# A change to a kernel

A Trainium2 kernel in raw Bass. Each change is traced through the code before it is run; then its result is given, and at the end why.

## The inputs

From the reference program:

~~~python
kernel_name = 'mk_cond_resid_d1_seqx_r2_0a40cd'
_drawn_inputs = setup_inputs
def setup_inputs(seed: int=0):
    np.random.seed(seed)
    _w = jnp.asarray
    def _rec_inputs():
        import jax
        import jax.numpy as jnp
        _rk = jax.random.key(seed)
        x = -0.000125 + 0.9999 * jax.random.normal(jax.random.fold_in(_rk, 1), (8, 512, 512), jnp.float32)
        _lenS = 512 - jax.random.randint(jax.random.fold_in(_rk, 7), (8,), 0, max(1, 512 // 4) + 1, jnp.int32)
        _lenS2 = 512 - jax.random.randint(jax.random.fold_in(_rk, 8), (8,), 0, max(1, 512 // 4) + 1, jnp.int32)
        cond_1024 = -0.00493535 + 1.00056 * jax.random.normal(jax.random.fold_in(_rk, 11), (8, 512), jnp.float32)
        return (x, cond_1024)
    x, cond_1024 = _rec_inputs()
    def _L0_cond_setup():
        import jax, jax.numpy as jnp
        import numpy as np
        INPUT_DIM = 512
        LATENT_DIM = 512
        key = jax.random.key(seed)
        ks = jax.random.split(key, 8)
        B, T = (64, 256)
        concat_dim = INPUT_DIM + LATENT_DIM
        s = lambda fan_in: 1.0 / np.sqrt(fan_in)
        return {'x': jax.random.normal(ks[0], (B, T, INPUT_DIM), dtype=jnp.float32), 'h0': jax.random.normal(ks[1], (B, LATENT_DIM), dtype=jnp.float32), 'w_W': jax.random.uniform(ks[2], (concat_dim, 2 * LATENT_DIM), jnp.float32, -s(concat_dim), s(concat_dim)), 'w_b': jax.random.uniform(ks[3], (2 * LATENT_DIM,), jnp.float32, -s(concat_dim), s(concat_dim)), 'wx_W': jax.random.uniform(ks[4], (INPUT_DIM, LATENT_DIM), jnp.float32, -s(INPUT_DIM), s(INPUT_DIM)), 'wx_b': jax.random.uniform(ks[5], (LATENT_DIM,), jnp.float32, -s(INPUT_DIM), s(INPUT_DIM)), 'wh_W': jax.random.uniform(ks[6], (LATENT_DIM, LATENT_DIM), jnp.float32, -s(LATENT_DIM), s(LATENT_DIM)), 'wh_b': jax.random.uniform(ks[7], (LATENT_DIM,), jnp.float32, -s(LATENT_DIM), s(LATENT_DIM))}
    _L0_cond_all = _L0_cond_setup()
    _L0_cond_in = {k: v for k, v in _L0_cond_all.items() if k in ('w_W', 'w_b', 'wx_W', 'wx_b', 'wh_W', 'wh_b')}
    del _L0_cond_all
    return {'x': x, 'cond_1024': cond_1024, 'L0_cond_w_W': _L0_cond_in['w_W'], 'L0_cond_w_b': _L0_cond_in['w_b'], 'L0_cond_wx_W': _L0_cond_in['wx_W'], 'L0_cond_wx_b': _L0_cond_in['wx_b'], 'L0_cond_wh_W': _L0_cond_in['wh_W'], 'L0_cond_wh_b': _L0_cond_in['wh_b']}
def setup_inputs(seed=0):
    import zlib
    import numpy as np
    out = dict(_drawn_inputs(seed))
    spreads = {}
    factors = {'L0_cond_w_b': 25.789, 'L0_cond_wx_b': 2.765, 'L0_cond_wh_b': 5.617}
    for name, (base, spread) in spreads.items():
        noise = np.random.default_rng([zlib.crc32(name.encode()), seed]).standard_normal(out[name].shape)
        drawn = base * np.exp(spread * noise) if base else spread * noise
        out[name] = jnp.asarray(drawn.astype(out[name].dtype))
    for name, factor in factors.items():
        out[name] = (out[name] * factor).astype(out[name].dtype)
    return out
~~~

## The kernel

This version passes the check below.

~~~python
import concourse.bass as bass
from concourse import mybir
from contextlib import ExitStack
F32 = mybir.dt.float32
ALU = mybir.AluOpType
ACT = mybir.ActivationFunctionType
P = 128
Q = 32
def build(nc, x, h0, w_h, w_x, b_x, b_h, out):
    KC, T, B = x.shape[1], x.shape[2], x.shape[3]
    GATES = 3
    R, M, Z = range(GATES)
    HALVES = 2
    HC = KC // HALVES
    HB = HC * B
    STEPS = 16
    BLOCKS = T // STEPS
    TOK = STEPS * B
    UNITS = HALVES * GATES * HC
    Y_HALF = STEPS // 2
    S = STEPS - 1
    TILES = P // Q
    COLS = GATES * P
    x_list = [(u, k) for u in range(UNITS) for k in range(KC)]
    X_FROM = [-(-len(x_list) * s // (STEPS - 1)) for s in range(STEPS)] + [len(x_list)]
    X_PLAN = [x_list[X_FROM[s]:X_FROM[s + 1]] for s in range(STEPS)]
    X_ENDS = [[u for u, k in plan if k == KC - 1] for plan in X_PLAN]
    RM_A = (0, P, 0)
    RMZ_B = (P, P + P // 2, 1)
    Z_A = (2 * P + P // 2, P // 2, 2)
    GROUP_BANKS = 3
    WX_PARTS = 6
    PAIR = 2
    TRI = 3
    REGION = HB * TRI
    HALF = REGION + 2
    ctx = ExitStack()
    with ctx:
        def sb(name, shape, dt=F32):
            return ctx.enter_context(nc.sbuf_tensor(name, shape, dt))
        def sem(name):
            return ctx.enter_context(nc.semaphore(name))
        def halves(name):
            return [sem(f"{name}{o}") for o in range(HALVES)]
        x_sb = sb("x_sb", [P, KC, T * B])
        wx = sb("wx", [P, UNITS, KC, P])
        wh = sb("wh", [P, KC, TILES, COLS])
        bias_x = sb("bias_x", [P, UNITS])
        bias_h = sb("bias_h", [P, KC])
        xg = sb("xg", [P, 2, STEPS, UNITS, B])
        h_0 = sb("h_0", [P, KC, B])
        h = sb("h", [P, STEPS, HALVES, HALF])
        y = sb("y", [P, KC, STEPS, B])
        turned = sb("turned", [P, HALVES, GATES, HC, Q])
        add = sb("add", [P, 2, HALVES, GATES, HB, PAIR])
        pre_r = sb("pre_r", [P, HALVES, HB])
        pre_z = sb("pre_z", [P, HALVES, HB])
        m_by = sb("m_by", [P, HALVES, HB, PAIR])
        m_pre = sb("m_pre", [P, HALVES, HB, PAIR])
        h_by = sb("h_by", [P, HALVES, HB, TRI])
        warm = sb("warm", [P, KC])
        ps = ctx.enter_context(nc.psum_tensor("ps", [P, 8, 512], F32))
        X_BANK = 4
        def h_of(s, k):
            o, ci = divmod(k, HC)
            at = 1 + TRI * B * ci + 1
            return h[:, s, o, at:at + TRI * (B - 1) + 1:TRI]
        def product_of(o, g):
            return turned[:, o, g, :, 0:B]
        def x_of(par, o, g):
            return add[:, par, o, g, :, 1].rearrange("p (c b) -> p c b", b=B)
        bias_loaded = sem("bias_loaded")
        h0_loaded = sem("h0_loaded")
        wh_loaded = sem("wh_loaded")
        wx_loaded = [sem(f"wx_loaded{i}") for i in range(WX_PARTS)]
        x0_loaded = sem("x0_loaded")
        x_loaded = sem("x_loaded")
        y_stored = sem("y_stored")
        start_h = sem("start_h")
        ps_cleared = sem("ps_cleared")
        constants = sem("constants")
        rm_a_done = sem("rm_a_done")
        z_a_done = sem("z_a_done")
        rmz_b_done = sem("rmz_b_done")
        rm_a_turned = sem("rm_a_turned")
        z_a_turned = sem("z_a_turned")
        rmz_b_turned = sem("rmz_b_turned")
        x_product = sem("x_product")
        r_summed = halves("r_summed")
        z_summed = halves("z_summed")
        r_ready = halves("r_ready")
        z_ready = halves("z_ready")
        m_pre_ready = halves("m_pre_ready")
        tanh_ready = halves("tanh_ready")
        h_ready = halves("h_ready")
        x_placed = sem("x_placed")
        hm_ready = halves("hm_ready")
        xg_ready = sem("xg_ready")
        xg_turned = sem("xg_turned")
        y_added = sem("y_added")
        block = ctx.enter_context(nc.Block())
        def held(eng, value):
            return value if isinstance(value, int) else eng.snap(value)
        @block.sync
        def _(sp):
            sp.sem_inc(y_stored, 16)
            x_flat = x.rearrange("p c t b -> p c (t b)")
            out_flat = out.rearrange("p c t b -> p c (t b)")
            sp.dma_start(x_sb[:, :, 0:TOK], x_flat[:, :, 0:TOK]).then_inc(x0_loaded, 16)
            for i in range(WX_PARTS):
                us = slice(i * UNITS // WX_PARTS, (i + 1) * UNITS // WX_PARTS)
                sp.dma_start(wx[:, us], w_x[:, us]).then_inc(wx_loaded[i], 16)
                if i == 0:
                    sp.dma_start(bias_x[:, :], b_x).then_inc(bias_loaded, 16)
                    sp.dma_start(bias_h[:, :], b_h).then_inc(bias_loaded, 16)
                    sp.dma_start(h_0[:, :, :], h0).then_inc(h0_loaded, 16)
            for k in range(KC):
                sp.dma_start(wh[:, k], w_h[:, k]).then_inc(wh_loaded, 16)
            sp.dma_start(x_sb[:, :, TOK:2 * TOK], x_flat[:, :, TOK:2 * TOK]).then_inc(x_loaded, 16)
            with sp.Fori(2, BLOCKS) as i:
                sp.wait_ge(x_loaded, sp.snap(i * 16 - 16))
                cols = bass.ds(sp.snap(i * TOK), TOK)
                sp.dma_start(x_sb[:, :, cols], x_flat[:, :, cols]).then_inc(x_loaded, 16)
            sp.wait_ge(x_loaded, (BLOCKS - 1) * 16)
            with sp.Fori(0, BLOCKS) as i:
                sp.wait_ge(y_added, sp.snap(i * STEPS + 2 * STEPS))
                sp.dma_start(out_flat[:, :, bass.ds(sp.snap(i * TOK), TOK)],
                             y[:, :, :, :].rearrange("p c t b -> p c (t b)")).then_inc(y_stored, 16)
            sp.wait_ge(y_stored, 16 * (BLOCKS + 1))
        @block.tensor
        def _(pe):
            def x_products(plan, i_next, unit0):
                for u, k in plan:
                    if k == 0 and not (isinstance(unit0, int) and unit0 + u < 2):
                        pe.wait_ge(xg_ready, unit0 + (u - 1))
                    cols = slice(0, TOK) if isinstance(i_next, int) else bass.ds(i_next * TOK, TOK)
                    if isinstance(i_next, int) and k == 0 and u * WX_PARTS % UNITS == 0:
                        pe.wait_ge(wx_loaded[u * WX_PARTS // UNITS], 16)
                    mm = pe.matmul(ps[:, X_BANK + u % 2, 0:TOK], wx[:, u, k, :], x_sb[:, k, cols],
                                   start=(k == 0), stop=(k == KC - 1))
                    if k == KC - 1:
                        mm.then_inc(x_product, 1)
            def products(group, half, s):
                at, cols, bank = group
                for k in range(half * HC, (half + 1) * HC):
                    for j in range(TILES):
                        mm = pe.matmul(ps[Q * j:Q * j + B, bank, 0:cols], h_of(s - 1 if s else S, k),
                                       wh[:, k, j, at:at + cols], start=(k == 0), stop=(k == KC - 1),
                                       tile_position=(0, Q * j))
                return mm
            def step(t0, s):
                nxt = held(pe, t0 + (s + 1))
                pe.wait_ge(h_ready[0], nxt)
                products(RM_A, 0, s)
                products(RMZ_B, 0, s)
                pe.wait_ge(h_ready[1], nxt)
                products(RM_A, 1, s).then_inc(rm_a_done, 1)
                products(Z_A, 0, s)
                products(Z_A, 1, s).then_inc(z_a_done, 1)
                products(RMZ_B, 1, s).then_inc(rmz_b_done, 1)
            pe.wait_ge(x0_loaded, 16)
            x_products(x_list, 0, 0)
            pe.wait_ge(wh_loaded, KC * 16)
            pe.wait_ge(ps_cleared, 1)
            with nc.Fori(0, BLOCKS - 1, engines=(mybir.EngineType.PE,), hint_back_edge=True) as i:
                t0 = pe.snap(i * STEPS)
                nxt_block = pe.snap(i + 1)
                unit0 = pe.snap(i * UNITS + UNITS)
                pe.wait_ge(x_loaded, pe.snap(i * 16 + 16))
                for s in range(STEPS):
                    step(t0, s)
                    x_products(X_PLAN[s], nxt_block, unit0)
            for s in range(STEPS):
                step(STEPS * (BLOCKS - 1), s)
        @block.scalar
        def _(act):
            def empty(u, which, unit0):
                act.wait_ge(bias_loaded, 2 * 16)
                act.wait_ge(x_product, unit0 + (u + 1))
                dst = xg[:, which, :, u, :].rearrange("p a t b -> p (a t) b")
                act.activation(dst, ps[:, X_BANK + u % 2, 0:TOK].rearrange("p (t b) -> p t b", b=B),
                               ACT.Identity, bias=bias_x[:, u:u + 1]).then_inc(xg_ready, 1)
            def place_x(which, s):
                dst = add[:, s % 2].rearrange("p o g i w -> p (o g i) w")[:, :, 1]
                act.activation(dst, xg[:, which, s].rearrange("p a u b -> p (a u b)"), ACT.Copy).then_inc(x_placed, 1)
            def reset(o, nxt):
                act.wait_ge(r_summed[o], nxt)
                act.activation(m_by[:, o, :, 1], pre_r[:, o, :], ACT.Sigmoid).then_inc(r_ready[o], 1)
            def update(o, nxt):
                act.wait_ge(z_summed[o], nxt)
                act.activation(h_by[:, o, :, 2], pre_z[:, o, :], ACT.Sigmoid).then_inc(z_ready[o], 1)
            def new(o, s, nxt):
                act.wait_ge(m_pre_ready[o], nxt)
                n_twice = h[:, s - 1 if s else S, o, 1:1 + REGION].rearrange("p (i w) -> p i w", w=TRI)[:, :, 0::2]
                act.activation(n_twice, m_pre[:, o, :, 1].unsqueeze(2).to_broadcast([P, HB, 2]), ACT.Tanh)\
                    .then_inc(tanh_ready[o], 1)
            def step(t0, s, this, other, unit0, last):
                nxt = held(act, t0 + (s + 1))
                reset(0, nxt)
                update(0, nxt)
                new(0, s, nxt)
                reset(1, nxt)
                update(1, nxt)
                new(1, s, nxt)
                if not last:
                    for u in X_ENDS[s]:
                        empty(u, other, unit0)
                if s < S:
                    place_x(this, s + 1)
                elif not last:
                    act.wait_ge(xg_ready, unit0 + UNITS)
                    act.sem_inc(xg_turned, 1)
                    place_x(other, 0)
            act.wait_ge(bias_loaded, 2 * 16)
            act.activation(warm[:, :], bias_h[:, :], ACT.Sigmoid)
            for u in range(UNITS):
                empty(u, slice(0, 1), 0)
            act.wait_ge(xg_ready, UNITS)
            place_x(slice(0, 1), 0)
            with nc.Fori(0, BLOCKS - 1, engines=(mybir.EngineType.Activation,), hint_back_edge=True) as i:
                t0 = act.snap(i * STEPS)
                this = bass.ds(act.snap(i % 2), 1)
                other = bass.ds(act.snap((i + 1) % 2), 1)
                unit0 = act.snap(i * UNITS + UNITS)
                for s in range(STEPS):
                    step(t0, s, this, other, unit0, False)
            final = slice((BLOCKS - 1) % 2, (BLOCKS - 1) % 2 + 1)
            for s in range(STEPS):
                step(STEPS * (BLOCKS - 1), s, final, None, None, True)
        @block.vector
        def _(dve):
            def turn(bank, o, g0, g1):
                cols = (g1 - g0) * HC * Q
                return dve.transpose(turned[:, o, g0:g1].rearrange("p g c q -> p (g c) q"),
                                     ps[:, bank, 0:cols].rearrange("p (c q) -> p c q", q=Q))
            def sum_r(o, par, nxt):
                dve.tensor_tensor(pre_r[:, o].rearrange("p (c b) -> p c b", b=B), product_of(o, R), x_of(par, o, R),
                                  ALU.add).then_inc(r_summed[o], 1)
            def sum_z(o, par, nxt):
                dve.tensor_tensor(pre_z[:, o].rearrange("p (c b) -> p c b", b=B), product_of(o, Z), x_of(par, o, Z),
                                  ALU.add).then_inc(z_summed[o], 1)
            def mix_m(o, par, nxt):
                dve.wait_ge(r_ready[o], nxt)
                dve.wait_ge(hm_ready[o], nxt)
                dve.tensor_tensor_scan(m_pre[:, o].rearrange("p i w -> p (i w)"),
                                       m_by[:, o].rearrange("p i w -> p (i w)"),
                                       add[:, par, o, M].rearrange("p i w -> p (i w)"), 0.0, ALU.mult, ALU.add)\
                    .then_inc(m_pre_ready[o], 1)
            def mix_h(o, s, nxt):
                dve.wait_ge(tanh_ready[o], nxt)
                dve.wait_ge(z_ready[o], nxt)
                dve.tensor_tensor_scan(h[:, s, o, 0:REGION], h_by[:, o].rearrange("p i w -> p (i w)"),
                                       h[:, s - 1 if s else S, o, 1:1 + REGION], 0.0, ALU.mult, ALU.add)\
                    .then_inc(h_ready[o], 1)
            def step(t0, i, s):
                nxt = held(dve, t0 + (s + 1))
                par = s % 2
                if s % Y_HALF == 0:
                    dve.wait_ge(y_added, held(dve, t0 + (s + Y_HALF)))
                dve.wait_ge(rm_a_done, nxt)
                turn(0, 0, R, Z).then_inc(rm_a_turned, 1)
                dve.wait_ge(rm_a_turned, nxt)
                dve.wait_ge(x_placed, nxt)
                sum_r(0, par, nxt)
                dve.wait_ge(z_a_done, nxt)
                turn(2, 0, Z, GATES).then_inc(z_a_turned, 1)
                mix_m(0, par, nxt)
                dve.wait_ge(z_a_turned, nxt)
                sum_z(0, par, nxt)
                dve.wait_ge(rmz_b_done, nxt)
                turn(1, 1, R, GATES).then_inc(rmz_b_turned, 1)
                dve.wait_ge(rmz_b_turned, nxt)
                sum_r(1, par, nxt)
                mix_h(0, s, nxt)
                sum_z(1, par, nxt)
                mix_m(1, par, nxt)
                mix_h(1, s, nxt)
            dve.memset(ps[:, 0:GROUP_BANKS, :], 0.0).then_inc(ps_cleared, 1)
            dve.memset(m_by[:, :, :, :], 0.0).then_inc(constants, 1)
            dve.memset(h_by[:, :, :, :], 0.0).then_inc(constants, 1)
            dve.memset(h[:, :, :, :], 0.0).then_inc(start_h, 1)
            dve.wait_ge(constants, 2)
            dve.memset(h_by[:, :, :, 1], -1.0).then_inc(constants, 1)
            dve.wait_ge(constants, 3)
            dve.wait_ge(ps_cleared, 1)
            dve.wait_ge(h0_loaded, 16)
            dve.wait_ge(start_h, 1)
            for o in range(HALVES):
                for ci in range(HC):
                    start = dve.tensor_copy(h_of(S, HC * o + ci), h_0[:, HC * o + ci, :])
                    start.then_inc(h_ready[o] if ci == HC - 1 else start_h, 1)
            dve.wait_ge(start_h, 1 + HALVES)
            with nc.Fori(0, BLOCKS - 1, engines=(mybir.EngineType.DVE,), hint_back_edge=True) as i:
                t0 = dve.snap(i * STEPS)
                for s in range(STEPS):
                    step(t0, i, s)
            for s in range(STEPS):
                step(STEPS * (BLOCKS - 1), BLOCKS - 1, s)
        @block.gpsimd
        def _(pool):
            def hidden(o, par, nxt):
                pool.wait_ge(rmz_b_turned if o else rm_a_turned, nxt)
                pool.tensor_tensor(add[:, par, o, M, :, 0].rearrange("p (c b) -> p c b", b=B), product_of(o, M),
                                   bias_h[:, HC * o:HC * (o + 1)].unsqueeze(2).to_broadcast([P, HC, B]), ALU.add)\
                    .then_inc(hm_ready[o], 1)
            def add_x(s, t0, nxt, after):
                if s == 0:
                    pool.wait_ge(y_stored, held(pool, t0 + 16))
                pool.wait_ge(h_ready[0], after)
                pool.wait_ge(h_ready[1], after)
                at = s * B
                cols = slice(t0 * B + at, t0 * B + at + B) if isinstance(t0, int) else bass.ds(t0 * B + at, B)
                hs = h[:, s, :, 1:1 + REGION].rearrange("p o (c b w) -> p o c b w", b=B, w=TRI)[:, :, :, :, 1]
                pool.tensor_tensor(y[:, :, s, :].rearrange("p (o c) b -> p o c b", c=HC),
                                   x_sb[:, :, cols].rearrange("p (o c) b -> p o c b", c=HC), hs, ALU.add)\
                    .then_inc(y_added, 1)
            def step(t0, s):
                nxt = held(pool, t0 + (s + 1))
                for o in range(HALVES):
                    hidden(o, s % 2, nxt)
                add_x(s, t0, nxt, held(pool, t0 + (s + 2)))
            pool.sem_inc(y_added, STEPS)
            pool.wait_ge(bias_loaded, 2 * 16)
            pool.wait_ge(x0_loaded, 16)
            with nc.Fori(0, BLOCKS - 1, engines=(mybir.EngineType.Pool,), hint_back_edge=True) as i:
                t0 = pool.snap(i * STEPS)
                for s in range(STEPS):
                    step(t0, s)
            pool.wait_ge(x_loaded, (BLOCKS - 1) * 16)
            for s in range(STEPS):
                step(STEPS * (BLOCKS - 1), s)
def kernel(x, cond_1024, L0_cond_w_W, L0_cond_w_b, L0_cond_wx_W, L0_cond_wx_b, L0_cond_wh_W, L0_cond_wh_b):
    import numpy as np
    import concourse.bacc as bacc
    from concourse.bass_utils import run_bass_kernel_spmd
    x, cond = np.asarray(x), np.asarray(cond_1024)
    w_W, wx_W, wh_W = np.asarray(L0_cond_w_W), np.asarray(L0_cond_wx_W), np.asarray(L0_cond_wh_W)
    w_b, wx_b, wh_b = np.asarray(L0_cond_w_b), np.asarray(L0_cond_wx_b), np.asarray(L0_cond_wh_b)
    B, T, D = x.shape
    KC = D // P
    J = P // Q
    def by_partition(a, axis):
        a = np.moveaxis(a, axis, 0)
        a = a.reshape(J, KC, Q, *a.shape[1:]).swapaxes(1, 2)
        return a.reshape(P, KC, *a.shape[3:])
    def gates(rz, m):
        return [rz[..., 0:D], m, rz[..., D:2 * D]]
    rows_h = by_partition(np.stack(gates(w_W[D:], wh_W), 1), 0)
    rows_x = by_partition(np.stack(gates(w_W[:D], wx_W), 1), 0)
    to_h = rows_h.reshape(P, KC, 3, J, 2, KC // 2, Q).transpose(0, 1, 3, 2, 4, 5, 6)
    rm_a, rmz_b = to_h[:, :, :, 0:2, 0], to_h[:, :, :, :, 1]
    z_a = to_h[:, :, :, 2, 0]
    h_cols = np.concatenate([a.reshape(P, KC, J, -1) for a in (rm_a, rmz_b, z_a)], 3)
    arrays = {
        "x": np.ascontiguousarray(by_partition(x, 2).transpose(0, 1, 3, 2)),
        "h0": np.ascontiguousarray(by_partition(cond, 1)),
        "w_h": np.ascontiguousarray(h_cols),
        "w_x": np.ascontiguousarray(rows_x.reshape(P, KC, 3, J, 2, KC // 2, Q).transpose(0, 4, 2, 5, 1, 3, 6)
                                    .reshape(P, 3 * KC, KC, P)),
        "b_x": np.ascontiguousarray(by_partition(np.stack(gates(w_b, wx_b), 1), 0).reshape(P, 2, KC // 2, 3)
                                    .transpose(0, 1, 3, 2).reshape(P, 3 * KC)),
        "b_h": np.ascontiguousarray(by_partition(wh_b, 0)),
    }
    nc = bacc.Bacc("TRN2", target_bir_lowering=False, num_devices=1)
    args = {n: nc.dram_tensor(f"in_{n}", a.shape, F32, kind="ExternalInput").ap() for n, a in arrays.items()}
    out = nc.dram_tensor("out_h", (P, KC, T, B), F32, kind="ExternalOutput").ap()
    build(nc, out=out, **args)
    r = run_bass_kernel_spmd(nc, [{f"in_{n}": a for n, a in arrays.items()}], core_ids=[0])
    got = r.results[0]["out_h"]
    got = got.reshape(J, Q, KC, T, B).transpose(4, 3, 0, 2, 1)
    return np.ascontiguousarray(got.reshape(B, T, D))
~~~

## The check

Each version is built for the chip and then run in the instruction-level simulator with its race detector on. The run must end, and the outputs must be finite and agree with the reference within bounds. A version can fail by a data race, a semaphore race, a deadlock, NaN or inf, wrong values, a read of memory that it has not written, or a refusal by the build. The simulator fills memory that was never written with NaN and refuses most reads of bytes that still belong to an earlier tile.

## Change 1, to the kernel above

~~~diff
--- before.py
+++ after.py
@@ -84,7 +84,8 @@
         rmz_b_done = sem("rmz_b_done")
         rm_a_turned = sem("rm_a_turned")
         z_a_turned = sem("z_a_turned")
-        rmz_b_turned = sem("rmz_b_turned")
+        rm_b_turned = sem("rm_b_turned")
+        z_b_turned = sem("z_b_turned")
         x_product = sem("x_product")
         r_summed = halves("r_summed")
         z_summed = halves("z_summed")
@@ -98,6 +99,7 @@
         xg_ready = sem("xg_ready")
         xg_turned = sem("xg_turned")
         y_added = sem("y_added")
+        y_taken = sem("y_taken")
         block = ctx.enter_context(nc.Block())
         def held(eng, value):
             return value if isinstance(value, int) else eng.snap(value)
@@ -117,15 +119,20 @@
             for k in range(KC):
                 sp.dma_start(wh[:, k], w_h[:, k]).then_inc(wh_loaded, 16)
             sp.dma_start(x_sb[:, :, TOK:2 * TOK], x_flat[:, :, TOK:2 * TOK]).then_inc(x_loaded, 16)
-            with sp.Fori(2, BLOCKS) as i:
-                sp.wait_ge(x_loaded, sp.snap(i * 16 - 16))
-                cols = bass.ds(sp.snap(i * TOK), TOK)
-                sp.dma_start(x_sb[:, :, cols], x_flat[:, :, cols]).then_inc(x_loaded, 16)
-            sp.wait_ge(x_loaded, (BLOCKS - 1) * 16)
-            with sp.Fori(0, BLOCKS) as i:
+            def store(i):
                 sp.wait_ge(y_added, sp.snap(i * STEPS + 2 * STEPS))
+                sp.sem_inc(y_taken, 1)
                 sp.dma_start(out_flat[:, :, bass.ds(sp.snap(i * TOK), TOK)],
                              y[:, :, :, :].rearrange("p c t b -> p c (t b)")).then_inc(y_stored, 16)
+            with sp.Fori(0, BLOCKS - 2) as i:
+                sp.wait_ge(x_loaded, sp.snap(i * 16 + 16))
+                cols = bass.ds(sp.snap(i * TOK + 2 * TOK), TOK)
+                sp.dma_start(x_sb[:, :, cols], x_flat[:, :, cols]).then_inc(x_loaded, 16)
+                store(i)
+            sp.wait_ge(x_loaded, (BLOCKS - 1) * 16)
+            sp.sem_inc(x_loaded, 16)
+            with sp.Fori(BLOCKS - 2, BLOCKS) as i:
+                store(i)
             sp.wait_ge(y_stored, 16 * (BLOCKS + 1))
         @block.tensor
         def _(pe):
@@ -152,6 +159,7 @@
                 nxt = held(pe, t0 + (s + 1))
                 pe.wait_ge(h_ready[0], nxt)
                 products(RM_A, 0, s)
+                pe.wait_ge(z_b_turned, nxt)
                 products(RMZ_B, 0, s)
                 pe.wait_ge(h_ready[1], nxt)
                 products(RM_A, 1, s).then_inc(rm_a_done, 1)
@@ -162,16 +170,14 @@
             x_products(x_list, 0, 0)
             pe.wait_ge(wh_loaded, KC * 16)
             pe.wait_ge(ps_cleared, 1)
-            with nc.Fori(0, BLOCKS - 1, engines=(mybir.EngineType.PE,), hint_back_edge=True) as i:
+            with nc.Fori(0, BLOCKS, engines=(mybir.EngineType.PE,), hint_back_edge=True) as i:
                 t0 = pe.snap(i * STEPS)
-                nxt_block = pe.snap(i + 1)
+                nxt_block = pe.snap((i + 1) % BLOCKS)
                 unit0 = pe.snap(i * UNITS + UNITS)
                 pe.wait_ge(x_loaded, pe.snap(i * 16 + 16))
                 for s in range(STEPS):
                     step(t0, s)
                     x_products(X_PLAN[s], nxt_block, unit0)
-            for s in range(STEPS):
-                step(STEPS * (BLOCKS - 1), s)
         @block.scalar
         def _(act):
             def empty(u, which, unit0):
@@ -194,7 +200,7 @@
                 n_twice = h[:, s - 1 if s else S, o, 1:1 + REGION].rearrange("p (i w) -> p i w", w=TRI)[:, :, 0::2]
                 act.activation(n_twice, m_pre[:, o, :, 1].unsqueeze(2).to_broadcast([P, HB, 2]), ACT.Tanh)\
                     .then_inc(tanh_ready[o], 1)
-            def step(t0, s, this, other, unit0, last):
+            def step(t0, s, this, other, unit0):
                 nxt = held(act, t0 + (s + 1))
                 reset(0, nxt)
                 update(0, nxt)
@@ -202,12 +208,11 @@
                 reset(1, nxt)
                 update(1, nxt)
                 new(1, s, nxt)
-                if not last:
-                    for u in X_ENDS[s]:
-                        empty(u, other, unit0)
+                for u in X_ENDS[s]:
+                    empty(u, other, unit0)
                 if s < S:
                     place_x(this, s + 1)
-                elif not last:
+                else:
                     act.wait_ge(xg_ready, unit0 + UNITS)
                     act.sem_inc(xg_turned, 1)
                     place_x(other, 0)
@@ -217,22 +222,19 @@
                 empty(u, slice(0, 1), 0)
             act.wait_ge(xg_ready, UNITS)
             place_x(slice(0, 1), 0)
-            with nc.Fori(0, BLOCKS - 1, engines=(mybir.EngineType.Activation,), hint_back_edge=True) as i:
+            with nc.Fori(0, BLOCKS, engines=(mybir.EngineType.Activation,), hint_back_edge=True) as i:
                 t0 = act.snap(i * STEPS)
                 this = bass.ds(act.snap(i % 2), 1)
                 other = bass.ds(act.snap((i + 1) % 2), 1)
                 unit0 = act.snap(i * UNITS + UNITS)
                 for s in range(STEPS):
-                    step(t0, s, this, other, unit0, False)
-            final = slice((BLOCKS - 1) % 2, (BLOCKS - 1) % 2 + 1)
-            for s in range(STEPS):
-                step(STEPS * (BLOCKS - 1), s, final, None, None, True)
+                    step(t0, s, this, other, unit0)
         @block.vector
         def _(dve):
-            def turn(bank, o, g0, g1):
+            def turn(bank, at, o, g0, g1):
                 cols = (g1 - g0) * HC * Q
                 return dve.transpose(turned[:, o, g0:g1].rearrange("p g c q -> p (g c) q"),
-                                     ps[:, bank, 0:cols].rearrange("p (c q) -> p c q", q=Q))
+                                     ps[:, bank, at:at + cols].rearrange("p (c q) -> p c q", q=Q))
             def sum_r(o, par, nxt):
                 dve.tensor_tensor(pre_r[:, o].rearrange("p (c b) -> p c b", b=B), product_of(o, R), x_of(par, o, R),
                                   ALU.add).then_inc(r_summed[o], 1)
@@ -258,23 +260,26 @@
                 if s % Y_HALF == 0:
                     dve.wait_ge(y_added, held(dve, t0 + (s + Y_HALF)))
                 dve.wait_ge(rm_a_done, nxt)
-                turn(0, 0, R, Z).then_inc(rm_a_turned, 1)
+                turn(0, 0, 0, R, Z).then_inc(rm_a_turned, 1)
                 dve.wait_ge(rm_a_turned, nxt)
                 dve.wait_ge(x_placed, nxt)
                 sum_r(0, par, nxt)
                 dve.wait_ge(z_a_done, nxt)
-                turn(2, 0, Z, GATES).then_inc(z_a_turned, 1)
-                mix_m(0, par, nxt)
+                turn(2, 0, 0, Z, GATES).then_inc(z_a_turned, 1)
                 dve.wait_ge(z_a_turned, nxt)
                 sum_z(0, par, nxt)
+                mix_m(0, par, nxt)
                 dve.wait_ge(rmz_b_done, nxt)
-                turn(1, 1, R, GATES).then_inc(rmz_b_turned, 1)
-                dve.wait_ge(rmz_b_turned, nxt)
+                turn(1, 0, 1, R, Z).then_inc(rm_b_turned, 1)
+                mix_h(0, s, nxt)
+                dve.wait_ge(rm_b_turned, nxt)
                 sum_r(1, par, nxt)
-                mix_h(0, s, nxt)
+                turn(1, P, 1, Z, GATES).then_inc(z_b_turned, 1)
+                dve.wait_ge(z_b_turned, held(dve, t0 + (s + 2)))
                 sum_z(1, par, nxt)
                 mix_m(1, par, nxt)
                 mix_h(1, s, nxt)
+            dve.sem_inc(z_b_turned, 1)
             dve.memset(ps[:, 0:GROUP_BANKS, :], 0.0).then_inc(ps_cleared, 1)
             dve.memset(m_by[:, :, :, :], 0.0).then_inc(constants, 1)
             dve.memset(h_by[:, :, :, :], 0.0).then_inc(constants, 1)
@@ -290,16 +295,14 @@
                     start = dve.tensor_copy(h_of(S, HC * o + ci), h_0[:, HC * o + ci, :])
                     start.then_inc(h_ready[o] if ci == HC - 1 else start_h, 1)
             dve.wait_ge(start_h, 1 + HALVES)
-            with nc.Fori(0, BLOCKS - 1, engines=(mybir.EngineType.DVE,), hint_back_edge=True) as i:
+            with nc.Fori(0, BLOCKS, engines=(mybir.EngineType.DVE,), hint_back_edge=True) as i:
                 t0 = dve.snap(i * STEPS)
                 for s in range(STEPS):
                     step(t0, i, s)
-            for s in range(STEPS):
-                step(STEPS * (BLOCKS - 1), BLOCKS - 1, s)
         @block.gpsimd
         def _(pool):
             def hidden(o, par, nxt):
-                pool.wait_ge(rmz_b_turned if o else rm_a_turned, nxt)
+                pool.wait_ge(rm_b_turned if o else rm_a_turned, nxt)
                 pool.tensor_tensor(add[:, par, o, M, :, 0].rearrange("p (c b) -> p c b", b=B), product_of(o, M),
                                    bias_h[:, HC * o:HC * (o + 1)].unsqueeze(2).to_broadcast([P, HC, B]), ALU.add)\
                     .then_inc(hm_ready[o], 1)
@@ -322,13 +325,10 @@
             pool.sem_inc(y_added, STEPS)
             pool.wait_ge(bias_loaded, 2 * 16)
             pool.wait_ge(x0_loaded, 16)
-            with nc.Fori(0, BLOCKS - 1, engines=(mybir.EngineType.Pool,), hint_back_edge=True) as i:
+            with nc.Fori(0, BLOCKS, engines=(mybir.EngineType.Pool,), hint_back_edge=True) as i:
                 t0 = pool.snap(i * STEPS)
                 for s in range(STEPS):
                     step(t0, s)
-            pool.wait_ge(x_loaded, (BLOCKS - 1) * 16)
-            for s in range(STEPS):
-                step(STEPS * (BLOCKS - 1), s)
 def kernel(x, cond_1024, L0_cond_w_W, L0_cond_w_b, L0_cond_wx_W, L0_cond_wx_b, L0_cond_wh_W, L0_cond_wh_b):
     import numpy as np
     import concourse.bacc as bacc
~~~

### Trace

1. The diff in order, with KC=4, T=512, B=8, BLOCKS=32, TOK=128, UNITS=12.
 - Semaphores: `rmz_b_turned` splits into `rm_b_turned` and `z_b_turned`; `y_taken` is new.
 - sync: x loads and stores share one loop of 30 trips, then `sem_inc(x_loaded, 16)`, then a store loop for blocks 30 and 31.
 - tensor: a `z_b_turned` wait before `products(RMZ_B, 0, s)` (bank 1); the loop runs 32 trips with `(i + 1) % BLOCKS`; the tail is gone.
 - scalar: 32 trips, `last` removed, so the final block also empties banks 4/5 into `xg` and places into `add`.
 - vector: `turn` gets a column offset; bank 1 is turned in two parts; `sum_z(0)` precedes `mix_m(0)` and `mix_h(0)` precedes `sum_r(1)`; `z_b_turned` is preset to 1; 32 trips.
 - gpsimd: `hidden(1)` waits on `rm_b_turned`; 32 trips; the final `x_loaded` wait is removed.

2. Does the sync loop starve tensor? Trip i waits `x_loaded` at 16i+16, loads block i+2, then stores block i once `y_added` reaches 16i+32. Tensor trip i needs 16i+16, which means block i+1, issued in sync trip i-1 before `store(i-1)`. Trip 0: block 1 was issued before the loop, block 2 is then issued, and `store(0)` waits for 32 = 16 preset + 16 adds. Trip 29 loads block 31 and raises the count to 31*16=496. Tensor trip 31 needs 512, and the `sem_inc` supplies it after sync's own wait for 496. No load depends on a store that depends on it, so this order closes.

3. Can different increments meet an `x_loaded` wait? The Trainium skill's DMA page warns that two DMAs in flight on one semaphore can fill a wait early. Each load follows a wait for the full count of the previous one, so only one is in flight. The added 16 comes after 496. Every threshold has one meaning.

4. Stores. `y_stored` is 16 at first and 16+16i after i stores. Pool at block i, s=0 waits for 16i+16: 16 at i=0, 272 at i=16, 512 at i=31. So `y` is rewritten only after the previous store lands, and `y_added` cannot pass 16i+32 before `store(i)` was issued. The final wait is 16*33=528=16+512. `y_taken` is incremented and never awaited, so it can block nothing.

5. Pool loses `pool.wait_ge(x_loaded, ...)`. Who orders its read of block 31 in `x_sb`? Tensor trip 30 waited for 496 before its steps. Those steps produce `rm_a_done`, then `rm_a_turned`, which pool awaits in `hidden(0)`. All of that precedes pool's block 31. For block 16, tensor trip 15 waited for 256, which covers blocks 1 to 16. Covered on every trip.

6. The extra x work in the last block. `nxt_block` is 32%32=0, so `x_sb` columns 0..127 are read, loaded under `x0_loaded`. `unit0` is 31*12+12=384; tensor waits `xg_ready` at 384+u-1 and scalar waits `x_product` at 384+u+1, the same two-bank alternation as on earlier trips. `other` is 0 while `this` is 1, so `xg` half 1 stays intact for reading. The last `place_x` writes `add[:, 0]` after step 15's `new(1)`; step 14, the last reader of parity 0, is finished by then, since `m_pre_ready` for step 15 follows it. Increments match waits and the engines end.

7. Split of bank 1. RMZ_B has 192 columns: three gates of HC*Q=64. `turn(1, 0, 1, R, Z)` takes 0..127, and `turn(1, P, 1, Z, GATES)` takes 128..191, written to `turned[:, 1, Z]`. The order R, M, Z matches `gates`. The values reach the right slots, in whole 32-wide blocks.

8. Can tensor overwrite bank 1 before the second turn? `h_ready[0]` now fires before the Z turn, and the RMZ_B half 0 of the next step would otherwise start. Tensor at global step n waits `z_b_turned` ≥ n+1. Preset 1 gives step 0 its pass; at step 1 it needs 2, so Z turn 0 must be complete; at step 511 it needs 512. Vector awaits `rm_b_turned` before issuing the Z turn, so both reads of bank 1 have finished. The bank collision described on the skill's PSUM page is excluded here. Banks 0 and 2 were turned and awaited before `mix_h(0)` issues, so RM_A half 0 is safe too. x products use banks 4 and 5.

9. `z_b_turned` values: vector waits t0+s+2, that is n+2 = 1 preset + n+1 turns. The preset is the first vector instruction, and a turn needs `rmz_b_done`, which needs tensor past its own wait. No later increment can satisfy an earlier wait: increment n+1 follows tensor's step n+1.

10. Reordered vector work. `sum_z(0)` follows `z_a_turned`, and scalar's `update(0)` follows `reset(0)`; `mix_m(0)` needs `r_ready[0]` and `hm_ready[0]`, both independent of later vector work. `mix_h(0)` needs `tanh_ready[0]` and `z_ready[0]`; scalar reaches those before `reset(1)`, which waits for `sum_r(1)`. No cycle. `rmz_b_done` of step n depends on the previous h and Z turn.

11. Same-engine hazards, since the skill's vector page says DRAIN does not make a read-after-write safe. `sum_r(1)` follows an explicit `rm_b_turned` wait, and `sum_z(1)` a `z_b_turned` wait. `mix_h(0)` reads what scalar completed under awaited semaphores, plus the previous h, whose completion tensor awaited before `rm_a_done`. `hidden(1)` reads `turned[:, 1, M]` while the Z turn writes other bytes; the next RM turn follows `hm_ready[1]`. `pre_z[0]` is rewritten only after `z_ready[0]` of the earlier step was awaited.

12. Slots of `h`: `mix_h(0, s)` still follows the step's `y_added` wait, t0+8 or t0+16, which covers pool's read of the same slots a block earlier. Operands are the same kinds on the same engines; dynamic columns reach at most 31*128+127=4095. `(i + 1) % BLOCKS` has the form already used for `other`.

13. Weighing: the riskiest new access is tensor's RMZ_B half 0 into bank 1 while its Z part is still to be turned, closed by `pe.wait_ge(z_b_turned, nxt)`. The final `x_loaded` count is closed by the sync `sem_inc`. No fault remains on the printed lines, so a pass is expected.

Verdict before the run: it passes the check (chance of passing: 88 in 100).

### Result

The version passed the check. It also gave the right result on a Trainium2 chip.

## Why change 1 passed

A near version failed with a data race:

~~~text
PsumBankConflict: PSUM bank conflict (core 0): PE WRITE(ps) and the earlier DVE READ(ps) both use PSUM bank 1, partitions 0-31, and nothing orders them: the earlier instruction is DVE instruction #18 and engine PE is only synchronized with DVE instructions through #16.
Prior Instruction I-2712 : DVE StreamTranspose out=[dt.float32@turned_set+320:[[384, 128], [1, 64]]] in=[dt.float32@ps_set+640:[[4096, 128], [1, 64]]]  update:S[z_b_turned]++1
[cut]
~~~

From that version to this one (the hunks that bear on the fault; 10 others are left out):

~~~diff
--- before.py
+++ after.py
@@ -154,4 +160,5 @@
                 pe.wait_ge(h_ready[0], nxt)
                 products(RM_A, 0, s)
+                pe.wait_ge(z_b_turned, nxt)
                 products(RMZ_B, 0, s)
                 pe.wait_ge(h_ready[1], nxt)
@@ -275,8 +276,9 @@
                 sum_r(1, par, nxt)
                 turn(1, P, 1, Z, GATES).then_inc(z_b_turned, 1)
-                dve.wait_ge(z_b_turned, nxt)
+                dve.wait_ge(z_b_turned, held(dve, t0 + (s + 2)))
                 sum_z(1, par, nxt)
                 mix_m(1, par, nxt)
                 mix_h(1, s, nxt)
+            dve.sem_inc(z_b_turned, 1)
             dve.memset(ps[:, 0:GROUP_BANKS, :], 0.0).then_inc(ps_cleared, 1)
             dve.memset(m_by[:, :, :, :], 0.0).then_inc(constants, 1)
~~~

The fragile place is PSUM bank 1. Vector now turns it in two parts, and `mix_h(0, s, nxt)`, which raises `h_ready[0]`, is issued before `turn(1, P, 1, Z, GATES)`. `h_ready[0]` therefore no longer tells tensor that bank 1 has been read out, yet tensor's next `products(RMZ_B, 0, s)` writes that bank.

The deciding rule comes from the message and the Trainium skill's PSUM page: two engines on one bank and quadrant need an order, even at disjoint columns. Here `pe.wait_ge(z_b_turned, nxt)` supplies it. With `dve.sem_inc(z_b_turned, 1)` as preset, step n waits for n+1, the preset plus n completed Z turns. Step 1 needs 2, so step 0's turn is over.

The near version lacked both lines, and its vector wait was `nxt`. Its message names a PE write and DVE #18 reading `ps` from column 640-512=128, updating `z_b_turned`. Counting vector's data instructions from 1 (five memsets, four copies, then step 0), #16 is `mix_h(0)`, the raiser of `h_ready[0]`, and #18 is the Z turn. The PE write is likely step 1's first RMZ_B product.

In the earlier kernel one turn read all 192 product columns of bank 1, and `rmz_b_turned` was awaited before `mix_h(0)`.

The trace in hindsight. The forecast was right and for the right cause: step 8 saw that `h_ready[0]` now fires before the Z turn and closed it with the tensor wait; step 9 checked the preset count. The recounts agree: 496 plus 16 gives 512 in steps 2 and 3, 528 in step 4, thresholds 2 and 512 in step 8. The pass settles, for the simulator, the doubts on the merged load and store loop, the removed pool wait and the extra x work of the last block; the chip's right result is separate evidence for that run. No step rested on left-out lines.

To carry over. When a PSUM read-out is split and a signal the writer waits on is moved ahead of the later part, check that the writer also waits for that later read of the bank, and count any preset into both sides' thresholds.
